# A change to a kernel

A Trainium2 kernel in Tile for eight cores. Each change is traced through the code before it is run; then its result is given, and at the end why.

## The inputs

From the reference program:

~~~python
kernel_name = 'mk_perceiver_d1_seqx_r2_522e7c'
~~~

The reference program's inputs, by name, type and shape, before any split over the cores:

~~~text
x: bfloat16 [1, 256, 512]
ctx_1024: bfloat16 [1, 25088, 512]
L0_xattn_Wq: bfloat16 [512, 512]
L0_xattn_Wk: bfloat16 [512, 512]
L0_xattn_Wv: bfloat16 [512, 512]
L0_xattn_gq: bfloat16 [32]
L0_xattn_bq: bfloat16 [32]
L0_xattn_gk: bfloat16 [32]
L0_xattn_bk: bfloat16 [32]
L0_xattn_Wp: bfloat16 [512, 512]
L0_xattn_bp: bfloat16 [512]
L0_attn_qkv_w: bfloat16 [512, 1536]
L0_attn_qkv_b: bfloat16 [1536]
L0_attn_out_w: bfloat16 [512, 512]
L0_attn_out_b: bfloat16 [512]
L0_ffn_ln_g: bfloat16 [512]
L0_ffn_ln_b: bfloat16 [512]
L0_ffn_router_w: bfloat16 [512, 8]
L0_ffn_up_W: bfloat16 [8, 512, 2048]
L0_ffn_up_b: bfloat16 [8, 2048]
L0_ffn_down_W: bfloat16 [8, 2048, 512]
L0_ffn_down_b: bfloat16 [8, 512]
L0_ffn_spec0_W: bfloat16 [2, 2048, 2048]
L0_ffn_spec0_b: bfloat16 [2, 2048]
L0_ffn_ln0_g: bfloat16 [2, 2048]
L0_ffn_ln0_b: bfloat16 [2, 2048]
L0_ffn_spec1a_W: bfloat16 [2, 2048, 1024]
L0_ffn_spec1a_b: bfloat16 [2, 1024]
L0_ffn_spec1b_W: bfloat16 [2, 1024, 2048]
L0_ffn_spec1b_b: bfloat16 [2, 2048]
L0_ffn_ln1_g: bfloat16 [2, 2048]
L0_ffn_ln1_b: bfloat16 [2, 2048]
L0_ffn_spec2_W: bfloat16 [2, 2048, 2048]
L0_ffn_spec2_b: bfloat16 [2, 2048]
~~~

## The kernel

This version passes the check below.

~~~python
from contextlib import ExitStack
import ml_dtypes
import numpy as np
import concourse.bass as bass
from concourse import mybir
BF = mybir.dt.bfloat16
F32 = mybir.dt.float32
I32 = mybir.dt.int32
ACT = mybir.ActivationFunctionType
OP = mybir.AluOpType
ALL = ("core_a", "core_b", "hbm")
GRP = [list(range(8))]
AX = mybir.AxisListType.X
def input_shard_spec():
    p = "L0_ffn_"
    s = {"ctx_1024": (None, ALL, None)}
    s[p + "up_W"] = (None, None, ALL)
    s[p + "up_b"] = (None, ALL)
    s[p + "down_W"] = (None, ALL, None)
    for n in ("spec0_W", "spec1a_W", "spec1b_W", "spec2_W"):
        s[p + n] = (None, None, ALL)
    for n in ("spec0_b", "ln0_g", "ln0_b", "spec1a_b", "spec1b_b", "ln1_g", "ln1_b", "spec2_b"):
        s[p + n] = (None, ALL)
    return s
def kernel(tc, ins, outs):
    nc = tc.nc
    V, S, P, G, D = nc.vector, nc.scalar, nc.tensor, nc.gpsimd, nc.sync
    pid = nc.sync.partition_id()
    f = lambda n: ins["L0_ffn_" + n]
    xa = lambda n: ins["L0_xattn_" + n]
    la = lambda n: ins["L0_attn_" + n]
    x, ctx, out = ins["x"], ins["ctx_1024"], outs[0]
    cen = np.zeros((128, 128), np.float32)
    for g in range(4):
        cen[32 * g:32 * g + 32, 32 * g:32 * g + 32] = np.eye(32) - 1 / 32
    msk = np.zeros((8, 128, 2, 32), np.float32)
    for c in range(8):
        for r in range(8):
            for h in range(2):
                for p in range(16):
                    msk[c, r * 16 + p, h] = (r * 32 + h * 16 + p) <= (c * 32 + np.arange(32))
    cst = np.concatenate([np.eye(128, dtype=np.float32), cen], 1).astype(ml_dtypes.bfloat16)
    cst_d = nc.inline_tensor(cst, name="cst_c")
    msk_d = nc.inline_tensor(msk.astype(ml_dtypes.bfloat16), name="msk_c")
    idf_d = nc.inline_tensor(np.eye(128, dtype=np.float32), name="idf_c")
    es = ExitStack()
    with es:
        W = es.enter_context(tc.sbuf_pool(name="persist", bufs=1))
        def T(shape, dt=BF, name=None):
            return W.tile(shape, dt, name=name)
        def rsqrt(pool, xin, yout, shape, iters, tag, flat=False):
            y = pool.tile(shape, F32, name=tag + "_y", tag=tag + "_y")
            t = pool.tile(shape, F32, name=tag + "_t", tag=tag + "_t")
            fl = (lambda a: a.rearrange("p a b -> p (a b)")) if flat else (lambda a: a)
            xin, yout, y, t = fl(xin), fl(yout), fl(y[:]), fl(t[:])
            V.tensor_scalar(y.bitcast(I32), xin.bitcast(I32), -0.5, float(0x5F3759DF), OP.mult, OP.add)
            for i in range(iters):
                V.scalar_tensor_tensor(t, y, -0.5, y, OP.mult, OP.mult)
                V.tensor_mul(t, t, xin)
                V.scalar_tensor_tensor(yout if i == iters - 1 else y, t, 1.5, y, OP.add, OP.mult)
        wpT = T([128, 4, 512], name="wpT")
        ones = T([128, 128], name="ones")
        xown = T([32, 512], name="xown")
        xTp = T([128, 4, 32], F32, name="xTp")
        cols = T([128, 80], F32, name="cols")
        dum = T([1, 1], F32, name="dum")
        cstt = T([128, 256], name="cstt")
        ident, cent = cstt[:, :128], cstt[:, 128:]
        gcol = T([128, 4], F32, name="gcol")
        gqs = T([128, 2], F32, name="gqs")
        qkvw = T([128, 4, 1536], name="qkvw")
        outw = T([128, 4, 512], name="outw")
        rw = T([128, 4, 8], name="rw")
        dnb = T([8, 512], name="dnb")
        vb = T([1, 512], name="vb")
        mask = T([128, 2, 32], name="mask")
        idf = T([128, 128], F32, name="idf")
        osb = T([128, 8, 4, 32], name="osb")
        oall = T([128, 8, 128], name="oall")
        ones5 = T([128, 128], name="ones5")
        mw = {n: T([128, 8 if n in ("up", "down") else 2, k, w], name=n) for n, k, w in
              (("up", 4, 256), ("spec1a", 16, 128), ("spec0", 16, 256), ("spec1b", 8, 256), ("spec2", 16, 256), ("down", 2, 512))}
        R = {}
        st1 = ExitStack()
        st1.enter_context(tc.manual_schedule(engines={mybir.EngineType.PE, mybir.EngineType.DVE, mybir.EngineType.Pool,
                                                      mybir.EngineType.Activation, mybir.EngineType.SP}))
        A = st1.enter_context(tc.sbuf_pool(name="s1", bufs=1))
        wkv = A.tile([128, 4, 2, 512], BF, name="wkv")
        qT = A.tile([128, 4, 256], BF, name="qT")
        ps0 = ExitStack()
        P0 = ps0.enter_context(tc.psum_pool(name="ps0", bufs=1))
        a0 = ExitStack()
        A0 = a0.enter_context(tc.sbuf_pool(name="s0", bufs=1))
        xn_ = A0.tile([128, 2, 512], BF, name="xnat")
        wk_n = A0.tile([128, 4, 512], BF, name="wk_n")
        wq_n = A0.tile([128, 4, 512], BF, name="wq_n", tag="wq_n", bufs=1)
        gr = A0.tile([4, 4, 32], BF, name="gr")
        rows = A.tile([80, 128], BF, name="rows")
        cT = [A.tile([128, 4, 512], BF, name="cT%d" % c, tag="cT%d" % c) for c in range(6)]
        cTs = A.tile([128, 4, 128], BF, name="cTs")
        warm = A0.tile([128, 512], BF, name="warm")
        V.memset(warm[:], 0.0)
        V.memset(ones[:], 1.0)
        S.activation(dum[:], ones[0:1, 0:1], ACT.Sigmoid)
        def load_chunk(c):
            D.dma_start_transpose(out=cT[c][:], in_=ctx[0, 512 * c:512 * c + 512])
        D.dma_start(out=xn_[:], in_=x[0].rearrange("(t p) c -> p t c", p=128))
        S.dma_start(out=cstt[:], in_=cst_d[:])
        D.dma_start(out=wq_n[:], in_=xa("Wq").rearrange("(o p) c -> p o c", p=128))
        S.dma_start(out=wk_n[:], in_=xa("Wk").rearrange("(o p) c -> p o c", p=128))
        load_chunk(0)
        for jp in range(2):
            D.dma_start_transpose(out=wkv[:, :, jp, 256:], in_=xa("Wv")[jp * 256:jp * 256 + 256])
        load_chunk(1)
        load_chunk(2)
        for i, n in enumerate(("gq", "bq", "gk", "bk")):
            S.dma_start(out=gr[i:i + 1], in_=xa(n).rearrange("(a b d) -> a b d", a=1, b=1).to_broadcast([1, 4, 32]))
        V.memset(ones5[:], 1.0 / 512)
        G.memset(cTs[:], 0.0)
        def mt(dt=F32, name="mt"):
            return P0.tile([128, 512] if dt == F32 else [128, 4, 128], dt, name=name, tag="mt", bufs=8)
        wps = mt(name="wps")
        for i in range(11):
            P.matmul(wps[:], lhsT=warm[:, :128], rhs=warm[:], start=True, stop=True)
        wqT = A0.tile([128, 4, 512], BF, name="wqT")
        def prep_w(nat, dst, v=lambda a: a):
            for c in range(4):
                ps = mt()
                for o in range(4):
                    P.matmul(ps[:, o * 128:o * 128 + 128], lhsT=nat[:, o, c * 128:c * 128 + 128], rhs=cent, start=True, stop=True)
                (V.tensor_copy if c % 2 else S.copy)(dst(c), v(ps[:]))
        xst = A0.tile([128, 2, 6], F32, name="xst")
        xmv = A0.tile([128, 2, 2], F32, name="xmv")
        xln = A0.tile([128, 2, 512], BF, name="xln")
        xlT = A0.tile([128, 4, 256], BF, name="xlT")
        for t in range(2):
            V.bn_stats(out=xst[:, t], in_=xn_[:, t])
        for t in range(2):
            V.bn_aggr(out=xmv[:, t], in_=xst[:, t])
        for t in range(2):
            V.tensor_scalar(xln[:, t], xn_[:, t], xmv[:, t, 0:1], None, OP.subtract)
        prep_w(wq_n, lambda c: wqT[:, c])
        for t in range(2):
            ps = mt(BF)
            for c in range(4):
                P.transpose(ps[:, c], xln[:, t, c * 128:c * 128 + 128], ident)
            V.tensor_copy(xlT[:, :, t * 128:t * 128 + 128], ps[:])
        ss4 = A0.tile([128, 4, 16], F32, name="ss4")
        sq4 = A0.tile([128, 4, 512], BF, name="sq4")
        r4 = A0.tile([128, 4, 16], F32, name="r4")
        n4 = A0.tile([128, 4, 512], BF, name="n4", tag="wq_n", bufs=1)
        def cTile(u):
            p, t = divmod(u, 25)
            return cTs[:] if t == 24 else cT[t // 4][:, :, (t % 4) * 128:(t % 4) * 128 + 128]
        def kv_mm(ps, u):
            for c in range(4):
                for g in range(4):
                    P.matmul(ps[32 * g:32 * g + 32], lhsT=cTile(u)[:, c, 32 * g:32 * g + 32], rhs=wkv[:, c, u // 25],
                             start=c == 0, stop=c == 3, tile_position=(0, 32 * g), skip_group_check=True)
        kvt = {}
        def kv_tile(a):
            kvt[a] = A.tile([128, 2, 512], BF, name="kv%d" % a, tag="kv", bufs=8)
            return kvt[a]
        kh_t = {}
        def khtile(a):
            kh_t[a] = A.tile([128, 4, 128], BF, name="kh%d" % a, tag="kh", bufs=5)
            return kh_t[a]
        h32 = lambda a: a.rearrange("p (h d) -> p h d", d=32)
        prep_w(wk_n, lambda c: wkv[:, c, :, :256], lambda a: a.rearrange("p (j n) -> p j n", j=2))
        p4 = []
        for t in range(2):
            ps = mt()
            for c in range(4):
                P.matmul(ps[:], lhsT=xlT[:, c, t * 128:t * 128 + 128], rhs=wqT[:, c], start=c == 0, stop=c == 3)
            S.activation(sq4[:, t], ps[:], ACT.Square)
            p4.append(ps)
        for a in (0, 2):
            ps = mt()
            for u in (a, a + 1):
                for c in range(4):
                    P.matmul(ps[:, (u - a) * 256:(u - a) * 256 + 256], lhsT=cTile(u)[:, c], rhs=wkv[:, c, 0, :256],
                             start=c == 0 and u == a, stop=c == 3, skip_group_check=True)
            S.activation(sq4[:, 2 + a // 2], ps[:], ACT.Square)
            p4.append(ps)
        for a in (0, 2):
            ps = mt()
            for u in (a, a + 1):
                for c in range(4):
                    P.matmul(ps[:, (u - a) * 256:(u - a) * 256 + 256], lhsT=cTile(u)[:, c], rhs=wkv[:, c, 0, 256:],
                             start=c == 0 and u == a, stop=c == 3, skip_group_check=True)
            S.copy(kv_tile(a)[:, :, 256:], ps[:].rearrange("p (u n) -> p u n", u=2))
        gps = mt(BF, "gps")
        P.transpose(gps[:, 0, :4], gr[:].rearrange("a b d -> a (b d)"), ident[:4, :4])
        def kv0(u):
            if u % 2 == 0:
                kv_tile(u)
            ps = mt()
            kv_mm(ps, u)
            S.copy(kvt[u - u % 2][:, u % 2], ps[:])
        kv0(4)
        kv0(5)
        xve = A0.tile([128, 2], F32, name="xve")
        V.tensor_scalar(xve[:], xmv[:, :, 1], 1e-5, 1e-5, OP.add, OP.mult)
        for h in range(2):
            V.tensor_reduce(out=ss4[:, 2 * h:2 * h + 2], in_=sq4[:, 2 * h:2 * h + 2].rearrange("p t (h d) -> p t h d", d=32), axis=AX, op=OP.add)
            if h == 0:
                for t in range(2):
                    V.tensor_scalar(ss4[:, t], ss4[:, t], 1 / 32, xve[:, t:t + 1], OP.mult, OP.add)
        V.tensor_scalar(ss4[:, 2:], ss4[:, 2:], 1 / 32, 1e-5, OP.mult, OP.add)
        rsqrt(A0, ss4[:], r4[:], [128, 4, 16], 2, "r4", flat=True)
        def mul4(t):
            V.tensor_tensor(out=h32(n4[:, t]), in0=h32(p4[t][:]), in1=r4[:, t].unsqueeze(2).to_broadcast([128, 16, 32]), op=OP.mult)
        def tr4(t):
            ps = mt(BF)
            for j in range(4):
                P.transpose(ps[:, j], n4[:, t, j * 128:j * 128 + 128], ident)
            return ps
        for t in (0, 1, 2):
            mul4(t)
        V.tensor_copy(gcol[:], gps[:, 0, :4])
        V.tensor_scalar(gqs[:], gcol[:, 0:2], 32 ** -0.5, None, OP.mult)
        gk, bk = gcol[:, 2:3], gcol[:, 3:4]
        for t in (0, 1, 2, 3):
            if t == 3:
                mul4(3)
            ps = tr4(t)
            if t < 2:
                V.tensor_scalar(qT[:, :, t * 128:t * 128 + 128], ps[:], gqs[:, 0:1], gqs[:, 1:2], OP.mult, OP.add)
            else:
                V.tensor_scalar(khtile(2 * t - 4)[:], ps[:], gk, bk, OP.mult, OP.add)
            if t == 2:
                kv0(6)
                kv0(7)
        ps0.close()
        a0.close()
        A1 = st1.enter_context(tc.sbuf_pool(name="s1b", bufs=1, reuse_waits="tile"))
        PS = st1.enter_context(tc.psum_pool(name="ps1", bufs=1, reuse_waits="tile"))
        def kv_step(u):
            if u % 2 == 0:
                kv_tile(u)
            ps = PS.tile([128, 512], F32, name="kvp", tag="kvp", bufs=1)
            kv_mm(ps, u)
            V.tensor_copy(kvt[u - u % 2][:, u % 2], ps[:])
        sq_t, ss_t, rs_t, kr_t = {}, {}, {}, {}
        def k_sq(a):
            sq_t[a] = A1.tile([128, 2, 256], BF, name="sq%d" % a, tag="sq", bufs=2)
            G.tensor_mul(sq_t[a][:], kvt[a][:, :, :256], kvt[a][:, :, :256])
        def k_red(a):
            s_ = a // 4
            if a % 4 == 0:
                ss_t[s_] = A1.tile([128, 2, 16], F32, name="ss%d" % s_, tag="ss", bufs=2)
                if a == 48:
                    V.memset(ss_t[s_][:], 32.0)
            V.tensor_reduce(out=ss_t[s_][:, (a // 2) % 2], in_=sq_t[a][:].rearrange("p u (h d) -> p (u h) d", d=32), axis=AX, op=OP.add)
        def newton_ops(s_):
            rs_t[s_] = A1.tile([128, 2, 16], BF, name="rs%d" % s_, tag="rs", bufs=2)
            y = A1.tile([128, 32], F32, name="ny", tag="ny", bufs=2)
            w = A1.tile([128, 32], F32, name="nu", tag="nu", bufs=2)
            fl = lambda a: a.rearrange("p a b -> p (a b)")
            x_, y_, u_, o_ = fl(ss_t[s_][:]), y[:], w[:], fl(rs_t[s_][:])
            ops = [lambda: V.tensor_scalar(x_, x_, 1 / 32, 1e-5, OP.mult, OP.add),
                   lambda: V.tensor_scalar(y_.bitcast(I32), x_.bitcast(I32), -0.5, float(0x5F3759DF), OP.mult, OP.add)]
            for i in range(2):
                ops += [lambda: V.scalar_tensor_tensor(u_, y_, -0.5, y_, OP.mult, OP.mult),
                        lambda: V.tensor_mul(u_, u_, x_),
                        lambda i=i: V.scalar_tensor_tensor(o_ if i else y_, u_, 1.5, y_, OP.add, OP.mult)]
            return ops
        def k_norm(a):
            kn = A1.tile([128, 2, 256], BF, name="kn%d" % a, tag="kn", bufs=3)
            r = rs_t[a // 4][:, (a // 2) % 2].rearrange("p (u h) -> p u h", u=2)
            for u in range(2):
                G.tensor_tensor(out=h32(kn[:, u]), in0=h32(kvt[a][:, u, :256]), in1=r[:, u].unsqueeze(2).to_broadcast([128, 8, 32]), op=OP.mult)
            kr_t[a] = A1.tile([128, 4, 128], BF, name="kr%d" % a, tag="kr", bufs=3)
            D.dma_start_transpose(out=kr_t[a][:], in_=kn[:].rearrange("p u n -> p (u n)"))
        def k_fin(a):
            V.tensor_scalar(khtile(a)[:], kr_t[a][:], gk, bk, OP.mult, OP.add)
        ats, ot = {}, {}
        def s_row(u):
            kh = kh_t[u - u % 2]
            X = [PS.tile([128, 2, 512], F32, name="sp", tag="sp", bufs=3) for _ in range(2)]
            for jj in range(2):
                for g in range(4):
                    r = slice(32 * g, 32 * g + 32)
                    P.matmul(X[g // 2][:, g % 2, jj * 256:jj * 256 + 256], lhsT=kh[r, 2 * (u % 2) + jj], rhs=qT[r, 2 * (u // 25) + jj],
                             start=True, stop=True, tile_position=(32 * g, 0))
            at = ats[u] = A1.tile([128, 4, 512], BF, name="at%d" % u, tag="at", bufs=4)
            for i in range(2):
                S.activation(at[:, 2 * i:2 * i + 2], X[i][:], ACT.Sigmoid)
        def av(u):
            jp, t = divmod(u, 25)
            if t == 0:
                ot[jp] = PS.tile([128, 2, 256], F32, name="OT%d" % jp, tag="OT", bufs=1)
            vv = kvt[u - u % 2]
            for jj in range(2):
                for g in range(4):
                    P.matmul(ot[jp][32 * g:32 * g + 32, jj], lhsT=vv[:, u % 2, 256 + (4 * jj + g) * 32:256 + (4 * jj + g) * 32 + 32],
                             rhs=ats[u][:, g, jj * 256:jj * 256 + 256], start=t == 0 and jj == 0, stop=t == 24,
                             tile_position=(0, 32 * g), skip_group_check=True)
            if t == 24:
                V.tensor_copy(osb[:, :, 2 * jp:2 * jp + 2].rearrange("p s j q -> p j s q"), ot[jp][:].rearrange("p j (s q) -> p j s q", s=8))
        def load_rest():
            n = 0
            yield lambda: D.dma_start(out=xown[:], in_=x[0, bass.ds(pid * 32, 32), :])
            for key, ap in (("bp", xa("bp").rearrange("(a p) -> a p", p=128)),
                            ("qkb", la("qkv_b")[0:1024].rearrange("(a p) -> a p", p=128)),
                            ("ob", la("out_b").rearrange("(a p) -> a p", p=128)),
                            ("lng", f("ln_g").rearrange("(a p) -> a p", p=128)),
                            ("lnb", f("ln_b").rearrange("(a p) -> a p", p=128)),
                            *[(k, f(k).rearrange("e (i p) -> (e i) p", p=128)) for k in
                              ("up_b", "spec0_b", "ln0_g", "ln0_b", "spec1a_b", "spec1b_b", "ln1_g", "ln1_b", "spec2_b")]):
                m = ap.shape[0]
                yield lambda n=n, m=m, ap=ap: D.dma_start(out=rows[n:n + m], in_=ap)
                R[key] = n
                n += m
            R["n"] = n
            yield lambda: D.dma_start(out=vb[:], in_=la("qkv_b")[1024:1536].rearrange("(a c) -> a c", a=1))
            yield lambda: D.dma_start(out=mask[:], in_=msk_d[bass.ds(pid, 1)].rearrange("a p h q -> (a p) h q"))
            yield lambda: D.dma_start(out=idf[:], in_=idf_d[:])
            yield lambda: D.dma_start(out=rw[:], in_=f("router_w").rearrange("(c p) e -> p c e", p=128))
            yield lambda: D.dma_start(out=dnb[:], in_=f("down_b")[:])
        def load_big():
            for h in range(2):
                yield lambda h=h: D.dma_start_transpose(out=wpT[:, :, 256 * h:256 * h + 256], in_=xa("Wp")[256 * h:256 * h + 256])
            for h in range(4):
                yield lambda h=h: D.dma_start(out=qkvw[:, h], in_=la("qkv_w")[128 * h:128 * h + 128])
            for h in range(2):
                yield lambda h=h: D.dma_start(out=outw[:, 2 * h:2 * h + 2], in_=la("out_w")[256 * h:256 * h + 256].rearrange("(c p) n -> p c n", p=128))
            for e in (1, 5, 0, 4, 2, 6, 3, 7):
                yield lambda e=e: D.dma_start(out=mw["up"][:, e], in_=f("up_W")[e].rearrange("(c p) n -> p c n", p=128))
            for n, h in (("spec1a", 2), ("spec0", 4), ("spec1b", 2), ("spec2", 4)):
                k = mw[n].shape[2] // h
                for e in range(2):
                    for i in range(h):
                        yield lambda n=n, e=e, i=i, k=k: D.dma_start(out=mw[n][:, e, i * k:i * k + k], in_=f(n + "_W")[e, i * k * 128:(i + 1) * k * 128].rearrange("(k p) n -> p k n", p=128))
            for e in (3, 7, 2, 0, 4, 6, 1, 5):
                yield lambda e=e: D.dma_start(out=mw["down"][:, e], in_=f("down_W")[e].rearrange("(i p) n -> p i n", p=128))
        loads, bigs = list(load_rest()), list(load_big())
        def next_load(q):
            if q:
                q.pop(0)()
        for a in (4, 6):
            k_sq(a)
        slot1 = [lambda: k_red(4), lambda: k_red(6)]
        nxt = 8
        nops = []
        for h in range(50):
            s_row(h)
            if h >= 2:
                av(h - 2)
            if h == 1:
                slot1 = newton_ops(1)
            if h % 4 == 3:
                nops = newton_ops((h + 5) // 4) if (h + 5) // 4 <= 12 else []
            mine, nops = nops[:4], nops[4:]
            for o in mine[:2]:
                o()
            for _ in range(2 if h < 2 else 1):
                if nxt < 50:
                    kv_step(nxt)
                    if nxt % 2:
                        k_sq(nxt - 1)
                    nxt += 1
            for o in mine[2:]:
                o()
            if h < 2:
                for o in slot1:
                    o()
            if h == 1:
                k_norm(4)
                k_norm(6)
            if h % 4 in (1, 2):
                a = h + 7 if h % 4 == 1 else h + 8
                if a < 50:
                    k_red(a)
            if h % 4 == 0 and h:
                for a in (h + 4, h + 6):
                    if a < 50:
                        k_norm(a)
            if h % 4 == 3:
                for a in (h + 1, h + 3):
                    if a < 50:
                        k_fin(a)
            if h in (0, 4, 8):
                load_chunk(3 + h // 4)
            if h == 5:
                D.dma_start_transpose(out=cTs[:, :, :64], in_=ctx[0, 3072:3136])
            if h >= 2:
                next_load(bigs)
                next_load(loads)
        while bigs:
            next_load(bigs)
        av(48)
        av(49)
        n = R["n"]
        ps = PS.tile([128, 4, 128], BF, name="rowps", tag="kvp", bufs=1)
        P.transpose(ps[:, 0, :n], rows[:n], ident[:n, :n])
        V.tensor_copy(cols[:, :n], ps[:, 0, :n])
        ps = PS.tile([128, 4, 128], BF, name="xops", tag="kvp", bufs=1)
        for c in range(4):
            P.transpose(ps[:, c, :32], xown[:, c * 128:c * 128 + 128], ident[:32, :32])
        V.tensor_tensor(out=xTp[:], in0=ps[:, :, :32], in1=cols[:, R["bp"]:R["bp"] + 4].unsqueeze(2).to_broadcast([128, 4, 32]), op=OP.add)
        def col(k, i=0, m=1):
            return cols[:, R[k] + i:R[k] + i + m]
        S.activation(dum[:], osb[0:1, 0, 3, 0:1], ACT.Exp)
        st1.close()
        def bcast(pairs, kind):
            with tc.collective(replica_groups=GRP, shared_outs=[d for d, _, _ in pairs], sems=1) as cc:
                (r,) = cc.sems
                tot = 0
                for d, s, pat in pairs:
                    kw = dict(sizes=pat[1]) if pat[1] else {}
                    kw[kind] = pat[0]
                    tot += cc.remote_dma_broadcast_einops(d, s, remote_sem=r, **kw)
                cc.wait_inc(r, tot, acquire=[d for d, _, _ in pairs])
        AG = ("R p f -> S p R f", None)
        A2A = ("R p S f -> S p R f", None)
        PT_ = ExitStack()
        B = PT_.enter_context(tc.sbuf_pool(name="s2", bufs=1))
        PT = PT_.enter_context(tc.psum_pool(name="ps2", bufs=1))
        bcast([(oall[:], osb[:].rearrange("p s j q -> p s (j q)"), A2A)], "rearrange")
        def pt(name, tag="pt", shape=(128, 4, 32), dt=F32, bufs=2):
            return PT.tile(list(shape), dt, name=name, tag=tag, bufs=bufs)
        ps = pt("osum")
        for r in range(8):
            P.matmul(ps[:].rearrange("p j q -> p (j q)"), lhsT=ident, rhs=oall[:, r], start=r == 0, stop=r == 7)
        oT = B.tile([128, 4, 32], BF, name="oT")
        V.tensor_copy(oT[:], ps[:])
        def proj(w, n, src, name, off=0):
            ps = pt(name, tag="pj", shape=(128, n, 32), bufs=1)
            for o in range(n):
                for c in range(4):
                    P.matmul(ps[:, o], lhsT=w[:, c, off + o * 128:off + o * 128 + 128], rhs=src[:, c],
                             start=o == 0 and c == 0, stop=c == 3, skip_group_check=True)
            return ps
        def bc4(a):
            return a.unsqueeze(1).to_broadcast([128, 4, 32])
        def cb(k, i=0, m=4):
            return col(k, i, m).unsqueeze(2).to_broadcast([128, m, 32])
        def centre(xb, xf, name):
            ps = pt(name + "m", shape=(128, 32))
            for c in range(4):
                P.matmul(ps[:], lhsT=ones5[:], rhs=xb[:, c], start=c == 0, stop=c == 3)
            d = B.tile([128, 4, 32], F32, name=name + "d")
            V.tensor_tensor(out=d[:], in0=xf[:], in1=bc4(ps[:]), op=OP.subtract)
            q = B.tile([128, 4, 32], BF, name=name + "q")
            V.tensor_mul(q[:], d[:], d[:])
            ps = pt(name + "v", shape=(128, 32))
            for c in range(4):
                P.matmul(ps[:], lhsT=ones5[:], rhs=q[:, c], start=c == 0, stop=c == 3)
            return d, ps
        ps = proj(wpT, 4, oT, "wp")
        x1b = B.tile([128, 4, 32], BF, name="x1b")
        x1 = B.tile([128, 4, 32], F32, name="x1")
        V.tensor_tensor(out=x1b[:], in0=ps[:], in1=xTp[:], op=OP.add)
        V.tensor_tensor(out=x1[:], in0=ps[:], in1=xTp[:], op=OP.add)
        d1, v1 = centre(x1b, x1, "l1")
        ve1 = B.tile([128, 32], F32, name="ve1")
        V.tensor_scalar(ve1[:], v1[:], 1e-5, None, OP.add)
        r1 = B.tile([128, 32], F32, name="r1")
        rsqrt(B, ve1[:], r1[:], [128, 32], 2, "l1n")
        xl = B.tile([128, 4, 32], BF, name="xl")
        V.tensor_tensor(out=xl[:], in0=d1[:], in1=bc4(r1[:]), op=OP.mult)
        x1o = B.tile([128, 4, 32], F32, name="x1o")
        G.tensor_tensor(out=x1o[:], in0=x1[:], in1=cb("ob"), op=OP.add)
        def elu1(off, name):
            ps = proj(qkvw, 4, xl, name, off)
            z = B.tile([128, 4, 32], F32, name="z" + name)
            V.tensor_tensor(out=z[:], in0=ps[:], in1=cb("qkb", off // 128), op=OP.add)
            zn = B.tile([128, 4, 32], F32, name="zn" + name)
            V.tensor_scalar(zn[:], z[:], 0.0, None, OP.min)
            ze = B.tile([128, 4, 32], F32, name="ze" + name)
            S.activation(ze[:], zn[:], ACT.Exp)
            o = B.tile([128, 4, 32], BF, name="e" + name)
            fl = lambda a: a[:].rearrange("p a b -> p (a b)")
            V.scalar_tensor_tensor(fl(o), fl(z), 0.0, fl(ze), OP.max, OP.add)
            return o
        va = B.tile([128, 4, 33], BF, name="va")
        G.memset(va[:, :, 32:], 1.0)
        kp = elu1(512, "k")
        vps = pt("vps", tag="vps", shape=(128, 128), bufs=1)
        for c in range(4):
            for j in range(4):
                P.matmul(vps[32 * j:32 * j + 32], lhsT=xl[:, c], rhs=qkvw[:, c, 1024 + j * 128:1152 + j * 128], start=c == 0, stop=False,
                         tile_position=(0, 32 * j), skip_group_check=True)
        for j in range(4):
            P.matmul(vps[32 * j:32 * j + 32], lhsT=ones[:1, :32], rhs=vb[:, j * 128:j * 128 + 128], start=False, stop=True,
                     tile_position=(0, 32 * j), skip_group_check=True)
        S.copy(va[:, :, :32], vps[:].rearrange("p (g d) -> p g d", d=32))
        kall = B.tile([128, 8, 4, 32], BF, name="kall")
        vaug = B.tile([128, 8, 4, 33], BF, name="vaug")
        bcast([(kall[:].rearrange("p r j q -> p r (j q)"), kp[:].rearrange("p j q -> p (j q)"), AG),
               (vaug[:].rearrange("p h a b -> p h (a b)"), va[:].rearrange("p a b -> p (a b)"),
                ("R (j h p) f -> S (R p) (j h) f", {"j": 4, "h": 2}))], "repeat")
        qp = elu1(0, "q")
        dum2 = B.tile([1, 1], F32, name="dum2")
        S.activation(dum2[:], qp[0:1, 0, 0:1], ACT.Gelu)
        kst = B.tile([128, 4, 2, 8, 16], BF, name="kst")
        for j in range(4):
            V.tensor_copy(kst[:, j].rearrange("p h r k -> p r h k"), kall[:, :, j].rearrange("p r (h k) -> p r h k", h=2))
        sc = pt("sc", tag="sc", shape=(128, 4, 2, 4, 2, 32), bufs=1)
        scs = B.tile([128, 4, 4, 2, 32], BF, name="scs")
        av_ = pt("av", tag="vps", shape=(128, 4, 33), bufs=1)
        for j in range(4):
            for h in range(2):
                for g in range(4):
                    P.matmul(sc[:, g, 0, j, h], lhsT=kst[32 * g:32 * g + 32, j, h].rearrange("p r k -> p (r k)"),
                             rhs=qp[32 * g:32 * g + 32, j], start=True, stop=True, tile_position=(32 * g, 0), skip_group_check=True)
        for g in range(4):
            V.tensor_tensor(out=scs[:, g], in0=sc[:, g, 0], in1=mask[:].unsqueeze(1).to_broadcast([128, 4, 2, 32]), op=OP.mult)
        for g in range(4):
            for j in range(4):
                for h in range(2):
                    P.matmul(av_[32 * g:32 * g + 32, j], lhsT=scs[:, g, j, h], rhs=vaug[:, 2 * j + h, g],
                             start=j == 0 and h == 0, stop=h == 1, tile_position=(0, 32 * g), skip_group_check=True)
        nr = B.tile([128, 4, 1], F32, name="nr")
        V.tensor_scalar(nr[:], av_[:, :, 32:], 1e-6, None, OP.add)
        V.reciprocal(nr[:], nr[:])
        ao = B.tile([128, 4, 32], BF, name="ao")
        V.tensor_tensor(out=ao[:], in0=av_[:, :, :32], in1=nr[:].to_broadcast([128, 4, 32]), op=OP.mult)
        aT = B.tile([128, 4, 32], BF, name="aT")
        V.transpose(aT[:].rearrange("p j q -> p (j q)"), ao[:].rearrange("p j q -> p (j q)"))
        ps = proj(outw, 4, aT, "ow")
        x2b = B.tile([128, 4, 32], BF, name="x2b")
        x2 = B.tile([128, 4, 32], F32, name="x2")
        V.tensor_tensor(out=x2b[:], in0=ps[:], in1=x1o[:], op=OP.add)
        V.tensor_tensor(out=x2[:], in0=ps[:], in1=x1o[:], op=OP.add)
        d2, v2 = centre(x2b, x2, "l2")
        ve2 = B.tile([128, 2, 32], F32, name="ve2")
        V.tensor_scalar(ve2[:, 0], v2[:], 1 + 1e-5, 1e-10, OP.mult, OP.add)
        V.tensor_scalar(ve2[:, 1], v2[:], 1e-5, None, OP.add)
        d2g = B.tile([128, 4, 32], F32, name="d2g")
        G.tensor_tensor(out=d2g[:], in0=d2[:], in1=cb("lng"), op=OP.mult)
        r2 = B.tile([128, 2, 32], F32, name="r2")
        rsqrt(B, ve2[:], r2[:], [128, 2, 32], 2, "l2n", flat=True)
        nxf = B.tile([128, 4, 32], F32, name="nxf")
        V.tensor_tensor(out=nxf[:], in0=d2g[:], in1=bc4(r2[:, 0]), op=OP.mult)
        nx = B.tile([128, 4, 32], BF, name="nx")
        V.tensor_tensor(out=nx[:], in0=nxf[:], in1=cb("lnb"), op=OP.add)
        nxa = W.tile([128, 8, 4, 32], BF, name="nxa")
        bcast([(nxa[:].rearrange("p r j q -> p r (j q)"), nx[:].rearrange("p j q -> p (j q)"), AG)], "repeat")
        hid = B.tile([128, 4, 32], F32, name="hid")
        xh = B.tile([128, 4, 32], F32, name="xh")
        lg = pt("lg", shape=(32, 8))
        for c in range(4):
            P.matmul(lg[:], lhsT=nx[:, c], rhs=rw[:, c], start=c == 0, stop=c == 3)
        lgs = B.tile([32, 8], F32, name="lgs")
        V.tensor_copy(lgs[:], lg[:])
        m8 = B.tile([32, 8], F32, name="m8")
        V.max(out=m8[:], in_=lgs[:])
        mid = B.tile([32, 1], F32, name="mid")
        V.tensor_tensor(out=mid[:], in0=m8[:, 0:1], in1=m8[:, 1:2], op=OP.add)
        V.tensor_scalar(mid[:], mid[:], 0.5, None, OP.mult)
        ld = B.tile([32, 8], F32, name="ld")
        V.tensor_scalar(ld[:], lgs[:], mid[:], None, OP.subtract)
        S.activation(ld[:], ld[:], ACT.Tanh)
        V.tensor_scalar(ld[:], ld[:], 0.5, 0.5, OP.mult, OP.add)
        wm = B.tile([32, 8], F32, name="wm")
        V.tensor_scalar(wm[:], lgs[:], m8[:, 1:2], None, OP.is_ge)
        wt = B.tile([32, 8], BF, name="wt")
        V.tensor_tensor(out=wt[:], in0=wm[:], in1=ld[:], op=OP.mult)
        ps = pt("wb", shape=(128, 8, 32))
        for e in range(8):
            P.matmul(ps[:, e], lhsT=wt[:, e:e + 1].to_broadcast([32, 128]), rhs=ident[:32, :32], start=True, stop=True,
                     skip_group_check=True)
        wb = B.tile([128, 256], BF, name="wb")
        V.tensor_copy(wb[:], ps[:].rearrange("p e q -> p (e q)"))
        wB = W.tile([128, 8, 8, 32], BF, name="wB")
        bcast([(wB[:].rearrange("p r e q -> p r (e q)"), wb[:], AG)], "repeat")
        ps = pt("wtp", shape=(8, 32), dt=BF)
        P.transpose(ps[:], wt[:], ident[:32, :32])
        wT = W.tile([8, 32], BF, name="wT")
        V.tensor_copy(wT[:], ps[:])
        G.tensor_tensor(out=hid[:], in0=d2[:], in1=bc4(r2[:, 1]), op=OP.mult)
        G.tensor_tensor(out=xh[:], in0=x2[:], in1=hid[:], op=OP.add)
        ps = pt("xht", shape=(128, 128))
        for c in range(4):
            P.matmul(ps[32 * c:32 * c + 32], lhsT=xh[:, c], rhs=idf[:], start=True, stop=True, tile_position=(0, 32 * c),
                     skip_group_check=True)
        xhT = W.tile([128, 128], F32, name="xhT")
        S.copy(xhT[:], ps[:])
        PT_.close()
        B = es.enter_context(tc.sbuf_pool(name="s3", bufs=1))
        PF = es.enter_context(tc.psum_pool(name="ps3", bufs=1))
        yp = PF.tile([128, 4, 256], F32, name="yp")
        def fz(name, shape=(128, 2, 256), dt=F32, tag="z", bufs=3):
            return PF.tile(list(shape), dt, name=name, tag=tag, bufs=bufs)
        es.enter_context(tc.manual_schedule(engines={mybir.EngineType.PE, mybir.EngineType.DVE, mybir.EngineType.Activation}))
        Hs = {e: B.tile([128, 8, 2, 256], BF, name="H%d" % e) for e in (1, 5, 0, 4, 2, 6)}
        T1 = {e: B.tile([128, 8, 256], BF, name="T1_%d" % e) for e in (1, 5)}
        SA = {p: B.tile([128, 8, 8], F32, name="SA%d" % p) for p in (0, 1)}
        dsts = [Hs[e][:].rearrange("p r i q -> p r (i q)") for e in Hs] + [T1[e][:] for e in T1] + [SA[p][:] for p in SA]
        ces = ExitStack()
        cc = ces.enter_context(tc.collective(replica_groups=GRP, shared_outs=dsts, sems=len(dsts)))
        def send(i, src):
            inc = cc.remote_dma_broadcast_einops(dsts[i], src, remote_sem=cc.sems[i], repeat=AG[0])
            cc.wait_inc(cc.sems[i], inc, acquire=[dsts[i]])
        h1, hw_ = {}, {}
        def up(e):
            ps = fz("up")
            for i in range(2):
                for c in range(4):
                    P.matmul(ps[:, i], lhsT=mw["up"][:, e, c, i * 128:i * 128 + 128], rhs=nxa[:, :, c, :],
                             start=i == 0 and c == 0, stop=c == 3, skip_group_check=True)
            h1[e] = B.tile([128, 2, 256], BF, name="h1_%d" % e, tag="h1", bufs=5)
            for i in range(2):
                S.activation(h1[e][:, i], ps[:, i], ACT.Gelu, bias=col("up_b", 2 * e + i))
        def weigh(e, h2):
            hw_[e] = B.tile([128, 2, 256], BF, name="hw%d" % e, tag="hw", bufs=4)
            for i in range(2):
                V.tensor_tensor(out=hw_[e][:, i].rearrange("p (r q) -> p r q", r=8), in0=h2[:, i].rearrange("p (r q) -> p r q", r=8),
                                in1=wB[:, :, e], op=OP.mult)
        ydone = [0]
        def down(e):
            ydone[0] += 1
            for o in range(4):
                for i in range(2):
                    P.matmul(yp[:, o], lhsT=mw["down"][:, e, i, o * 128:o * 128 + 128], rhs=hw_[e][:, i],
                             start=ydone[0] == 1 and i == 0 and o % 2 == 0, stop=ydone[0] == 8 and i == 1, skip_group_check=True)
        def spec(w, src, nk):
            ps = fz("sp")
            for i in range(2):
                for k in range(nk):
                    P.matmul(ps[:, i], lhsT=w[:, k, i * 128:i * 128 + 128], rhs=src(k), start=i == 0 and k == 0, stop=k == nk - 1,
                             skip_group_check=True)
            return ps
        zz = {}
        st = {p: B.tile([128, 2, 4], F32, name="st%d" % p) for p in (0, 1)}
        def z_evac(e, ps, b):
            z = zz[e] = B.tile([128, 2, 256], BF, name="zz%d" % e, tag="zz", bufs=4)
            q = B.tile([128, 2, 256], BF, name="zq%d" % e, tag="zq", bufs=2)
            for i in range(2):
                S.activation(z[:, i], ps[:, i], ACT.Identity, bias=col(*b(i)))
            V.tensor_mul(q[:], z[:], z[:])
            return z, q
        def stats(zq, p, n):
            ps = fz("st", (128, 2, 2), tag="m", bufs=2)
            for k in range(2):
                for t in range(2):
                    for i in range(2):
                        P.matmul(ps[:, k, t:t + 1], lhsT=zq[k][:, i, t * 128:t * 128 + 128], rhs=ones[:, :1],
                                 start=t == 0 and k == 0 and i == 0, stop=i == 1, skip_group_check=True)
            V.tensor_copy(st[p][:, n], ps[:].rearrange("p k t -> p (k t)"))
        def ln_coef(p):
            r = B.tile([128, 8], F32, name="r%d" % p)
            V.tensor_reduce(out=r[:], in_=SA[p][:].rearrange("p r k -> p k r"), axis=AX, op=OP.add)
            V.tensor_scalar(r[:], r[:], 1 / 2048, None, OP.mult)
            m, q = [r[:].rearrange("p (n k t) -> p n k t", n=2, k=2)[:, :, k] for k in range(2)]
            vr = B.tile([128, 2, 2], F32, name="vr%d" % p)
            V.tensor_mul(vr[:], m, m)
            V.tensor_tensor(out=vr[:], in0=q, in1=vr[:], op=OP.subtract)
            V.tensor_scalar(vr[:], vr[:], 0.0, 1e-5, OP.max, OP.add)
            ab = B.tile([128, 2, 2, 2], F32, name="ab%d" % p)
            rsqrt(B, vr[:], ab[:, 0], [128, 2, 2], 2, "lnr%d" % p, flat=True)
            V.tensor_mul(ab[:, 1], m, ab[:, 0])
            hl = B.tile([128, 2, 8], BF, name="hl%d" % p)
            fl = ab[:].rearrange("p k n t -> p (k n t)")
            V.tensor_copy(hl[:, 0], fl)
            V.tensor_tensor(out=hl[:, 1], in0=fl, in1=hl[:, 0], op=OP.subtract)
            return hl
        def ln_bcast(hl, n):
            ps = fz("lb", (128, 2, 2, 128), tag="m", bufs=2)
            for k in range(2):
                for t in range(2):
                    for v in range(2):
                        i = k * 4 + n * 2 + t
                        P.matmul(ps[:, k, t], lhsT=hl[:, v, i:i + 1].to_broadcast([128, 128]), rhs=ident,
                                 start=k == 0 and t == 0 and v == 0, stop=v == 1, skip_group_check=True)
            return ps
        def ln_apply(e, ps):
            zh = B.tile([128, 2, 256], BF, name="zh%d" % e, tag="zh", bufs=2)
            tm = B.tile([128, 2, 256], F32, name="tm%d" % e, tag="tm", bufs=2)
            bb = lambda k: ps[:, k].rearrange("p t q -> p (t q)").unsqueeze(1).to_broadcast([128, 2, 256])
            V.tensor_tensor(out=tm[:], in0=zz[e][:], in1=bb(0), op=OP.mult)
            V.tensor_tensor(out=zh[:], in0=tm[:], in1=bb(1), op=OP.subtract)
            return zh
        def h2_tile(e):
            return B.tile([128, 2, 256], BF, name="h2_%d" % e, tag="h2", bufs=3)
        fl3 = lambda a: a[:].rearrange("p i q -> p (i q)")
        order = list(Hs)
        for e in (1, 5, 0, 4):
            up(e)
            send(order.index(e), fl3(h1[e]))
        t1 = {}
        def s1a(n, e):
            ps = fz("s1a", (128, 256))
            for k in range(16):
                P.matmul(ps[:], lhsT=mw["spec1a"][:, n, k], rhs=Hs[e][:, k // 2, k % 2], start=k == 0, stop=k == 15)
            t1[e] = B.tile([128, 256], BF, name="t1_%d" % e)
            S.activation(t1[e][:], ps[:], ACT.Gelu, bias=col("spec1a_b", n))
            send(6 + n, t1[e][:])
        for e in (2, 6, 3, 7):
            up(e)
            if e == 3:
                weigh(3, h1[3])
            if e == 7:
                weigh(7, h1[7])
        s1a(0, 1)
        send(4, fl3(h1[2]))
        s1a(1, 5)
        send(5, fl3(h1[6]))
        down(3)
        down(7)
        H_ = lambda e: (lambda k: Hs[e][:, k // 2, k % 2])
        z0 = z_evac(0, spec(mw["spec0"][:, 0], H_(0), 16), lambda i: ("spec0_b", i))
        p4_ = spec(mw["spec0"][:, 1], H_(4), 16)
        stats(z0, 0, 0)
        z4 = z_evac(4, p4_, lambda i: ("spec0_b", 2 + i))
        p1_ = spec(mw["spec1b"][:, 0], lambda k: T1[1][:, k], 8)
        stats(z4, 0, 1)
        send(8, st[0][:].rearrange("p n k -> p (n k)"))
        z1 = z_evac(1, p1_, lambda i: ("spec1b_b", i))
        p5_ = spec(mw["spec1b"][:, 1], lambda k: T1[5][:, k], 8)
        stats(z1, 1, 0)
        z5 = z_evac(5, p5_, lambda i: ("spec1b_b", 2 + i))
        def act2(e, ps, b, g=None):
            h = h2_tile(e)
            for i in range(2):
                S.activation(h[:, i], ps[:, i], ACT.Gelu, bias=col(*b(i)), scale=col(*g(i)) if g else 1.0)
            weigh(e, h)
        p2_ = spec(mw["spec2"][:, 0], H_(2), 16)
        stats(z5, 1, 1)
        send(9, st[1][:].rearrange("p n k -> p (n k)"))
        hl0 = ln_coef(0)
        act2(2, p2_, lambda i: ("spec2_b", i))
        p6_ = spec(mw["spec2"][:, 1], H_(6), 16)
        for n, e in enumerate((0, 4)):
            zh = ln_apply(e, ln_bcast(hl0, n))
            act2(e, zh, lambda i: ("ln0_b", 2 * n + i), lambda i: ("ln0_g", 2 * n + i))
        down(2)
        hl1 = ln_coef(1)
        act2(6, p6_, lambda i: ("spec2_b", 2 + i))
        lb = [ln_bcast(hl1, n) for n in range(2)]
        down(0)
        down(4)
        for n, e in enumerate((1, 5)):
            zh = ln_apply(e, lb[n])
            h = h2_tile(e)
            for i in range(2):
                V.tensor_scalar(h[:, i], zh[:, i], col("ln1_g", 2 * n + i), col("ln1_b", 2 * n + i), OP.mult, OP.add)
            weigh(e, h)
        down(6)
        down(1)
        down(5)
        ysb = [B.tile([128, 8, 2, 32], BF, name="ysb%d" % h) for h in range(2)]
        yall = [W.tile([128, 8, 64], BF, name="yall%d" % h) for h in range(2)]
        for h, e in ((0, V.tensor_copy), (1, S.copy)):
            e(ysb[h][:].rearrange("p s j q -> p j s q"), yp[:, 2 * h:2 * h + 2].rearrange("p j (s q) -> p j s q", s=8))
        ces.close()
        bcast([(yall[h][:], ysb[h][:].rearrange("p s j q -> p s (j q)"), A2A) for h in range(2)], "rearrange")
        ps = fz("ysum", (128, 128), tag="m", bufs=2)
        for o in range(4):
            P.matmul(ps[32 * o:32 * o + 32], lhsT=wT[:], rhs=dnb[:, o * 128:o * 128 + 128], start=True, stop=False,
                     tile_position=(0, 32 * o), skip_group_check=True)
        for r in range(8):
            for o in range(4):
                P.matmul(ps[32 * o:32 * o + 32], lhsT=yall[o // 2][:, r, (o % 2) * 32:(o % 2) * 32 + 32], rhs=ident, start=False, stop=r == 7,
                         tile_position=(0, 32 * o), skip_group_check=True)
        fo = B.tile([128, 128], BF, name="fo")
        V.tensor_tensor(out=fo[:], in0=ps[:], in1=xhT[:], op=OP.add)
        fa = W.tile([128, 8, 128], BF, name="fa")
        bcast([(fa[:], fo[:], AG)], "repeat")
        od = out[0].rearrange("(r q) (o f) -> o q r f", q=32, o=4)
        for o in range(4):
            (D if o % 2 else S).dma_start(out=od[o], in_=fa[32 * o:32 * o + 32])
~~~

## The check

Each version is built for the chip and then run in the instruction-level simulator with its race detector on. The run must end, and the outputs must be finite and agree with the reference within bounds. A version can fail by a data race, a semaphore race, a deadlock, NaN or inf, wrong values, a read of memory that it has not written, or a refusal by the build. The simulator fills memory that was never written with NaN and refuses most reads of bytes that still belong to an earlier tile. Tile gives a tile its slot at its first write; tiles of one tag take their slots in the order in which the code first writes them, while other ready work may be reordered; a deadlock over slots is found when the kernel is built.

## Change 1, to the kernel above

~~~diff
--- before.py
+++ after.py
@@ -107,7 +107,7 @@
         D.dma_start(out=xn_[:], in_=x[0].rearrange("(t p) c -> p t c", p=128))
         S.dma_start(out=cstt[:], in_=cst_d[:])
         D.dma_start(out=wq_n[:], in_=xa("Wq").rearrange("(o p) c -> p o c", p=128))
-        S.dma_start(out=wk_n[:], in_=xa("Wk").rearrange("(o p) c -> p o c", p=128))
+        D.dma_start(out=wk_n[:], in_=xa("Wk").rearrange("(o p) c -> p o c", p=128))
         load_chunk(0)
         for jp in range(2):
             D.dma_start_transpose(out=wkv[:, :, jp, 256:], in_=xa("Wv")[jp * 256:jp * 256 + 256])
@@ -145,6 +145,8 @@
             for c in range(4):
                 P.transpose(ps[:, c], xln[:, t, c * 128:c * 128 + 128], ident)
             V.tensor_copy(xlT[:, :, t * 128:t * 128 + 128], ps[:])
+        for i in range(4):
+            P.matmul(wps[:], lhsT=warm[:, :128], rhs=warm[:], start=True, stop=True)
         ss4 = A0.tile([128, 4, 16], F32, name="ss4")
         sq4 = A0.tile([128, 4, 512], BF, name="sq4")
         r4 = A0.tile([128, 4, 16], F32, name="r4")
@@ -159,7 +161,7 @@
                              start=c == 0, stop=c == 3, tile_position=(0, 32 * g), skip_group_check=True)
         kvt = {}
         def kv_tile(a):
-            kvt[a] = A.tile([128, 2, 512], BF, name="kv%d" % a, tag="kv", bufs=8)
+            kvt[a] = A.tile([128, 2, 512], BF, name="kv%d" % a, tag="kv", bufs=9)
             return kvt[a]
         kh_t = {}
         def khtile(a):
@@ -338,50 +340,51 @@
         def next_load(q):
             if q:
                 q.pop(0)()
+        load_chunk(3)
         for a in (4, 6):
             k_sq(a)
-        slot1 = [lambda: k_red(4), lambda: k_red(6)]
         nxt = 8
-        nops = []
         for h in range(50):
             s_row(h)
             if h >= 2:
                 av(h - 2)
-            if h == 1:
-                slot1 = newton_ops(1)
-            if h % 4 == 3:
-                nops = newton_ops((h + 5) // 4) if (h + 5) // 4 <= 12 else []
-            mine, nops = nops[:4], nops[4:]
-            for o in mine[:2]:
+            nops = []
+            if h in (1, 2):
+                nops = newton_ops(h) if h == 1 else []
+            elif h % 4 == 1 and (h + 7) // 4 <= 12:
+                nops = newton_ops((h + 7) // 4)
+            for o in nops[:3]:
                 o()
-            for _ in range(2 if h < 2 else 1):
+            for i in range(2 if h < 4 else 1):
                 if nxt < 50:
                     kv_step(nxt)
-                    if nxt % 2:
+                    if nxt % 2 or nxt == 49:
                         k_sq(nxt - 1)
                     nxt += 1
-            for o in mine[2:]:
+                for o in nops[3:6] if i == 0 else []:
+                    o()
+            if h == 0:
+                k_red(4)
+                k_red(6)
+            if h in (1, 2):
+                k_red(6 + 2 * h)
+            for o in nops[6:]:
                 o()
-            if h < 2:
-                for o in slot1:
+            if h == 2:
+                for o in newton_ops(2):
                     o()
-            if h == 1:
-                k_norm(4)
-                k_norm(6)
-            if h % 4 in (1, 2):
-                a = h + 7 if h % 4 == 1 else h + 8
+            if h >= 3 and h % 4 in (3, 0):
+                a = h + 9 if h % 4 == 3 else h + 10
                 if a < 50:
                     k_red(a)
-            if h % 4 == 0 and h:
-                for a in (h + 4, h + 6):
-                    if a < 50:
-                        k_norm(a)
-            if h % 4 == 3:
-                for a in (h + 1, h + 3):
-                    if a < 50:
-                        k_fin(a)
-            if h in (0, 4, 8):
-                load_chunk(3 + h // 4)
+            for a in ((4, 6) if h == 1 else (8, 10) if h == 3 else (h + 6, h + 8) if h % 4 == 2 and h > 2 else ()):
+                if a < 50:
+                    k_norm(a)
+            a = {3: 4, 4: 6, 5: 8, 6: 10}.get(h) if h < 7 else h + 3 if h % 4 == 1 else h + 4 if h % 4 == 2 else None
+            if a is not None and a < 50:
+                k_fin(a)
+            if h in (0, 2):
+                load_chunk(4 + h // 2)
             if h == 5:
                 D.dma_start_transpose(out=cTs[:, :, :64], in_=ctx[0, 3072:3136])
             if h >= 2:
~~~

### Trace

1. The hunks in order.
 - `wk_n` load: queue moves from `S` to `D`; same buffer.
 - Four more matmuls into `wps` (PSUM tag `mt`, 8 slots) from `warm`, after the two `xlT` transposes.
 - Tag `kv`: `bufs` 8 to 9, 2048 bytes more per partition.
 - Main loop: `load_chunk(3)` moves ahead of it, and chunks 4 and 5 move to h=0 and h=2. Two `kv_step` calls run for h<4. `newton_ops`, `k_red`, `k_norm` and `k_fin` move to new trips. These touch tags `sq` (2), `ss` (2), `rs` (2), `ny`/`nu` (2), `kn` (3), `kr` (3), `kh` (5), `kv` (9), plus `cT[3..5]`.

2. `wk_n` on SP: does any reader lose its producer? The reader is `prep_w(wk_n, ...)`, and Tile tracks the tile access whichever queue issues the DMA. Nothing on SP before it waits on PE. It is a plain copy among transposes, all from SP, so the Trainium skill's DMA page demands no serialization of two transposing streams. Closed.

3. `wps`: has its slot been handed on before the new writes? The `mt` tiles written by then are `wps`, four from `prep_w(wq_n)` and two transposes, seven in all. The eighth and ninth come from `prep_w(wk_n)`; the ninth is the first that could take the slot of `wps`. All `wps` accessors are TensorE matmuls that precede that ninth tile's matmuls on the same manually ordered engine. `warm` was set by `V.memset(warm[:], 0.0)` and lives in `A0`, still open. Operands are the same as in the first eleven: `start=True`, one bank, 512 fp32. Closed.

4. Space, in bytes per partition.
 - Persist without `mw`: 4096+256+1024+512+320+4+512+16+8 = 6748; `qkvw` 12288 and `outw` 4096 give 23132; `rw`, `dnb`, `vb`, `mask`, `idf` add 2752, giving 25884; `osb`, `oall`, `ones5` add 4352, giving 30236.
 - `mw`: 16384+8192+16384+8192+16384+16384 = 81920, giving 112156.
 - Later `W` tiles (`nxa` 2048, `wB` 4096, `wT` 64, `xhT` 512, `yall` 2048, `fa` 2048) = 10816, giving 122972.
 - `s1`: `wkv` 8192, `qT` 2048, `cT` 24576, `cTs` 1024, `rows` 256, `kv` 9×2048 = 18432, `kh` 5120, total 59648.
 - `s0`: `xnat` 2048, `wk_n` 4096, `wq_n` 4096, `gr` 256, `warm` 1024, `wqT` 4096, `xln` 2048, `xlT` 2048, `sq4` 4096, about 1100 of small ones, about 24900.
 - `s1b`: `sq` 2048, `ss` 256, `rs` 128, `ny`/`nu` 512, `kn` 3072, `kr` 3072, `at` 16384, total 25472.
 
 Of the two totals, with `s0` or with `s1b`, the larger is 122972+59648+25472 = 208092, against about 208 KiB. About 4900 bytes remain, and rounding of the few tiny tiles costs well under 1 KiB. It fits, though not by much.

5. `kv_step` pace and `cT`. h=0: u=8,9; h=1: 10,11; h=2: 12,13; h=3: 14,15; from h=4, u=h+12, ending with 49 at h=37. `cT[3]` is first read at u=12 (h=2), loaded before the loop. `cT[4]` is read at u=16 (h=4), loaded at h=0. `cT[5]` is read at u=20 (h=8), loaded at h=2 by `load_chunk(4 + h // 2)`. `cTs` is read at u=24 (h=12), loaded at h=5. Each load precedes its reader in the code, so each dependency is recorded.

6. `kv` slots: could tile a be written while tile a-18 is still needed? Tile 18 is written at h=6 and needs tile 0, last read by `av(1)` at h=3. In general it is written at h=a-12, while `av(a-17)` runs at h=a-15. Its `k_norm` runs far earlier. Three trips of room; closed.

7. `sq` (2 slots) and `k_red`. `k_sq(4)`, `k_sq(6)` come first. At h=0 `k_sq(8)` on Pool needs the slot of `sq4`, released by `k_red(4)`, which is coded after it on Vector. Is that a cycle? Vector reaches `k_red(4)` after the copies of u=8,9, which wait only on PE, and PE does not wait on Pool's `k_sq(8)`. So Pool just waits. `k_sq(10)` at h=1 follows `k_red(6)` at h=0; `k_sq(12)` at h=2 follows `k_red(8)` at h=1; `k_sq(14)` at h=3 follows `k_red(10)` at h=2. Later, `k_sq(a)` runs at a-11 and `k_red(a-4)` at a-13 or a-14. The condition `nxt % 2 or nxt == 49` adds nothing, since 49 is odd. Each `k_red(a)` also finds its data: 12 at h=3 (squared h=2), 14 at h=4 (h=3), 16 at h=7 (h=5), 18 at h=8 (h=7), 48 at h=39 (h=37).

8. Newton steps: is every index produced once, after its sums? s=1 at h=1, with sums 4 and 6 from h=0. s=2 at h=2, after `k_red(8)` (h=1) and `k_red(10)`, which stands above the `newton_ops(2)` loop in the same trip. Then h=5 gives s=3 with sums from h=3,4; h=9 gives 4 with sums from h=7,8; h=41 gives 12 with its sum from h=39 and the other half from `V.memset(ss_t[s_][:], 32.0)`. h=45 gives 13, excluded.

 The eight operations run as [:3], [3:6], [6:]. The middle part belongs to `i == 0` and sits outside `if nxt < 50`, so it still runs at h=41 when `nxt` is 50. No operation is dropped or repeated. At h=1 `k_red(8)` falls between operations but uses `ss_t[2]`, another tile.

 Slots: `ss3` is written at h=3 and needs `ss1`, finished at h=1. `ss4` at h=7 needs `ss2`, finished at h=2. `rs3` at h=5 needs `rs1`, read by `k_norm(4)`/`(6)` at h=1. Closed.

9. `k_norm` runs 4,6 at h=1; 8,10 at h=3; 12,14 at h=6; 16,18 at h=10; 44,46 at h=38; 48 at h=42. Each follows its `rs_t`: h=1, h=2, h=5, h=9, h=37, h=41.
 `k_fin` runs 4 at h=3, 6 at h=4, 8 at h=5, 10 at h=6, 12 at h=9, 14 at h=10, 46 at h=42, 48 at h=45. The even a from 4 to 48 are each covered once. `s_row(a)` first needs a at h=a, at least one trip later (4: h=3 against 4).

10. `kr`/`kn` (3 slots): can SP block for ever? At h=3 the transpose into `kr10` is the fourth tile and waits for `k_fin(4)`, coded later in that trip on Vector. `k_fin(4)` needs `kr4`, whose DMA precedes on SP. Vector's earlier work at h=3, copies of 14 and 15 and `k_red(12)`, needs PE, `cT[3]` (issued earlier on SP) and `k_sq(12)`, which precedes `k_norm(8)` on Pool. Nothing there waits on `kr10`. `kn10` needs only the transpose of `kn4`. Later, `kr12` and `kr14` at h=6 need `k_fin(6)` (h=4) and `k_fin(8)` (h=5); `kr16` and `kr18` at h=10 need `k_fin(10)` (h=6) and `k_fin(12)` (h=9); `kr20` and `kr22` at h=14 need 14 (h=10) and 16 (h=13). No cycle.

11. `kh` (5 slots): order 0,2,4,6,8,10. `kh10` at h=6 replaces `kh0`, last read by `s_row(1)`. `kh12` at h=9 replaces `kh2`, last read at h=3. `kh18` at h=14 replaces `kh8`, read at h=9. Closed. The PSUM tags `sp` (6 banks), `kvp` and `OT` are untouched, and Vector and Pool operands keep their shapes and memories.

12. Weighing: no fault was met. The riskiest new wait is the transpose into `kr10` at h=3, closed by `k_fin(a)` taking `{3: 4, ...}`, which needs only an earlier SP transfer. The next is the space, with about 4.9 kB left. The forecast is a pass.

Verdict before the run: it passes the check (chance of passing: 90 in 100).

### Result

The version passed the check.

## Why change 1 passed

A near version read memory that it had not written, or went out of bounds:

~~~text
concourse.bass_interp.WorkerFailure: Worker process crashed during simulation: 1 (exit code 1), 2 (exit code 1), 3 (exit code 1), 4 (exit code 1), 5 (exit code 1), 6 (exit code 1), 7 (exit code 1), 8 (exit code 1)
Worker 1 raised RuntimeError: Attempt to read data for sbuf tensor cT4_146 (id: 42) accessed memory that's uninitialized
(The other workers' errors are in this exception's `raised`, and on stderr.)
~~~

From that version to this one:

~~~diff
--- before.py
+++ after.py
@@ -341,4 +341,5 @@
             if q:
                 q.pop(0)()
+        load_chunk(3)
         for a in (4, 6):
             k_sq(a)
@@ -383,6 +384,6 @@
             if a is not None and a < 50:
                 k_fin(a)
-            if h in (0, 4, 8):
-                load_chunk(3 + h // 4)
+            if h in (0, 2):
+                load_chunk(4 + h // 2)
             if h == 5:
                 D.dma_start_transpose(out=cTs[:, :, :64], in_=ctx[0, 3072:3136])
~~~

It could most easily have broken at the source chunks. The change lets two `kv_step` calls run for `h < 4`, so u=12,13 fall at h=2, 14,15 at h=3, 16 at h=4 and 20 at h=8. `cTile` maps u=16 to `cT[4]` and u=20 to `cT[5]`.

The near version kept `if h in (0, 4, 8)` with `load_chunk(3 + h // 4)`, which stands below the `kv_step` loop in the trip. Chunk 4 was therefore loaded at h=4, after `kv_step(16)` had read it. The message names exactly that tensor: `cT4_146`, "uninitialized". Chunk 5 had the same fault at h=8 (not run, the first error came earlier). `cT[3]`, loaded at h=0 and read at h=2, was safe there.

The version here issues `load_chunk(3)` before the loop and `load_chunk(4 + h // 2)` at h=0 and 2, so chunks 4 and 5 come four and six trips ahead of their readers. In the original kernel the old trips were protected by the slower pace, `range(2 if h < 2 else 1)`: u=16 came at h=6 and u=20 at h=10.

The rule, from the code's order and the message: Tile can make a read wait only for a write that the code places before it.

On a chip. No chip run of this version is shown, and a pass in the simulator leaves that open.

The trace in hindsight. The forecast was right. Step 5 decided it: it paired u=12, 16, 20 and 24 with h=2, 4, 8 and 12 and set each chunk load before its reader, which is the near version's fault. Its numbers recount correctly, as do the 208092 bytes of step 4 and the slot orders of steps 6 to 11.



The pass settles the doubts over the space of step 4 and the `kr10` wait of step 10. Step 12 ranked that wait as the riskiest; the near run shows a break at the chunk loads instead. Step 4 rested on an estimate for rounding of the tiny tiles.

To carry over. When a change raises the pace of a consumer loop, recompute the trip in which each loaded buffer is first read, and check that its load stands earlier in the code, also within the same trip.
